# A change to a kernel

A Trainium2 kernel in raw Bass. Each change is traced through the code before it is run; then its result is given, and at the end why.

## The inputs

From the reference program:

~~~python
kernel_name = 'mk_dlrm_tower_d1_rec_r8_3e640b'
~~~

The reference program's inputs, by name, type and shape:

~~~text
dense_ctx: float32 [2048, 16]
ids: int32 [2048, 32]
tbl_0: float32 [1250, 64]
tbl_1: float32 [1250, 64]
tbl_2: float32 [1000, 64]
tbl_3: float32 [12500, 64]
tbl_4: float32 [125000, 64]
tbl_5: float32 [1250, 64]
tbl_6: float32 [1000, 64]
tbl_7: float32 [1250, 64]
tbl_8: float32 [1250, 64]
tbl_9: float32 [125000, 64]
tbl_10: float32 [1000, 64]
tbl_11: float32 [12500, 64]
tbl_12: float32 [1000, 64]
tbl_13: float32 [1000, 64]
tbl_14: float32 [125000, 64]
tbl_15: float32 [1000, 64]
tbl_16: float32 [1000, 64]
tbl_17: float32 [12500, 64]
tbl_18: float32 [1250, 64]
tbl_19: float32 [1000, 64]
tbl_20: float32 [12500, 64]
tbl_21: float32 [1000, 64]
tbl_22: float32 [1250, 64]
tbl_23: float32 [1000, 64]
tbl_24: float32 [1000, 64]
tbl_25: float32 [1000, 64]
tbl_26: float32 [1250, 64]
tbl_27: float32 [1250, 64]
tbl_28: float32 [12500, 64]
tbl_29: float32 [12500, 64]
tbl_30: float32 [1000, 64]
tbl_31: float32 [1000, 64]
W_top1: float32 [512, 512]
b_top1: float32 [512]
W_top2: float32 [512, 256]
b_top2: float32 [256]
W_top3: float32 [256, 1]
L0_rec_kernel: float32 [64, 496, 64]
~~~

## The kernel

This version passes the check below.

~~~python
from contextlib import ExitStack
import numpy as np
import concourse.bass as bass
from concourse import mybir
F32 = mybir.dt.float32
F32R = mybir.dt.float32r
I32 = mybir.dt.int32
U32 = mybir.dt.uint32
ALU = mybir.AluOpType
ACT = mybir.ActivationFunctionType
BATCH, FIELDS, DIM, DENSE = 2048, 32, 64, 16
H1, H2 = 512, 256
PAIRS = FIELDS * (FIELDS - 1) // 2
PHASES = FIELDS // 2
N = 256
SUBS = N // 128
TILES = BATCH // N
K_COLS = PAIRS * DIM
PIECE = 1024
PIECES = K_COLS // PIECE
Z_BLOCKS = (PAIRS + DENSE) // 128
H1_BLOCKS, H2_BLOCKS = H1 // 128, H2 // 128
MLP_STEPS = H1_BLOCKS + H2_BLOCKS + 1
MLP_AT = {2: 0, 4: 1, 6: 2, 8: 3, 10: 4, 12: 5, 14: 6}
STAGE_SLOTS = 8
MOVING_SLOTS = 4
T_SLOTS = 2
PROD_SLOTS = 3
REDUCE_LAG = 2
K_SLOTS = 3
def plan():
    k_order, at = [], {}
    for m in range(PHASES):
        for k in range(m):
            for c in (2 * m, 2 * m + 1):
                for r in (2 * k, 2 * k + 1):
                    at[(r, c)] = len(k_order) * DIM
                    k_order.append((r, c))
        at[(2 * m, 2 * m + 1)] = len(k_order) * DIM
        k_order.append((2 * m, 2 * m + 1))
    items = []
    for m in range(PHASES):
        for k in range(0, m - 1, 2):
            chunks = [(at[(2 * kk, c)], 2 * DIM, c) for kk in (k, k + 1) for c in (2 * m, 2 * m + 1)]
            items.append({"m": m, "k": k, "tail": None, "chunks": chunks})
        if m % 2:
            chunks = [(at[(2 * m - 2, c)], 2 * DIM, c) for c in (2 * m, 2 * m + 1)]
            chunks += [(at[(2 * n, 2 * n + 1)], DIM, 2 * n + 1) for n in (m - 1, m)]
            items.append({"m": m, "k": m - 1, "tail": m // 2, "chunks": chunks})
    def pair_row(r, c):
        return r * (FIELDS - 1) - r * (r - 1) // 2 + c - r - 1
    z_rows = [None] * (PAIRS + DENSE)
    per_block = len(items) // Z_BLOCKS
    for i, item in enumerate(items):
        for q, (_, columns, c) in enumerate(item["chunks"]):
            row = 128 * (i // per_block) + 32 * q + 2 * (i % per_block)
            if columns == DIM:
                z_rows[row] = pair_row(c - 1, c)
                z_rows[row + 1] = PAIRS + 2 * item["tail"] + q - 2
            else:
                k = item["k"] + (q // 2 if item["tail"] is None else 0)
                z_rows[row] = pair_row(2 * k, c)
                z_rows[row + 1] = pair_row(2 * k + 1, c)
    assert sorted(z_rows) == list(range(PAIRS + DENSE))
    return [pair_row(r, c) for r, c in k_order], items, z_rows
K_ORDER, ITEM_LIST, Z_ROWS = plan()
ITEMS = len(ITEM_LIST)
ITEMS_PER_BLOCK = ITEMS // Z_BLOCKS
FIRST_ITEM = [next(i for i, x in enumerate(ITEM_LIST) if x["m"] >= m) for m in range(PHASES)]
LAST_ITEM = [max(i for i, x in enumerate(ITEM_LIST) if x["m"] == m | 1) for m in range(PHASES)]
TAIL_ITEM = [i for i, x in enumerate(ITEM_LIST) if x["tail"] is not None]
LAST_USE = [FIRST_ITEM[PHASES - 1] + k // 2 for k in range(PHASES - 1)] + [ITEMS - 1]
EARLY = 4
PREPARE = {i: [] for i in range(ITEMS + 1)}
for _p in range(EARLY, PHASES):
    PREPARE[FIRST_ITEM[_p - EARLY + 1]].append((0, _p))
for _p in range(EARLY - 1):
    PREPARE[FIRST_ITEM[PHASES - 1] + 3 + _p].append((1, _p))
PREPARE[ITEMS].append((1, EARLY - 1))
def last_piece(i):
    return max(col + width - 1 for col, width, _ in ITEM_LIST[i]["chunks"]) // PIECE
K_LEAD = 4
K_AT = {i: [] for i in range(ITEMS)}
for _piece in range(PIECES):
    _first = next(i for i in range(ITEMS) if last_piece(i) >= _piece)
    K_AT[max(0, _first - K_LEAD)].append(_piece)
def wait_count(engine, semaphore, count):
    if isinstance(count, int) and count <= 0:
        return
    engine.wait_ge(semaphore, count)
def dlrm_tower(nc, ids, tables, kernel, w1, b1, w2, b2, w3, dense, sel_in, ident_in, y_out):
    ctx = ExitStack()
    with ctx:
        def sb(name, shape, dt=F32):
            return ctx.enter_context(nc.sbuf_tensor(name, shape, dt))
        def sem(name):
            return ctx.enter_context(nc.semaphore(name))
        k_halves = sb("k_halves", [128, K_COLS], F32R)
        stage = sb("stage", [128, STAGE_SLOTS, SUBS, 2 * DIM])
        e_t = sb("e_t", [128, PHASES, N])
        split = sb("split", [128, 2, 2, N], F32R)
        moving = sb("moving", [128, MOVING_SLOTS, 2, 2, N], F32R)
        prod = sb("prod", [128, PROD_SLOTS, 4, N])
        tail_prod = sb("tail_prod", [128, 2, 2, N])
        k_raw = sb("k_raw", [128, K_SLOTS, PIECE])
        w1_sb = k_raw[:, 0:2, :].rearrange("p a (b n) -> p (a b) n", n=H1)
        w2_sb = k_raw[:, 2, :].rearrange("p (b n) -> p b n", n=H2)
        z_sb = sb("z_sb", [128, Z_BLOCKS, N])
        h1_sb = sb("h1_sb", [128, H1_BLOCKS, N])
        y_sb = h1_sb[0:1, 0, :]
        h2_sb = sb("h2_sb", [128, H2_BLOCKS, N])
        w3_sb = sb("w3_sb", [128, H2_BLOCKS])
        b1_sb = sb("b1_sb", [128, H1_BLOCKS])
        b2_sb = sb("b2_sb", [128, H2_BLOCKS])
        sel = sb("sel", [128, 62])
        ident = sb("ident", [128, 128])
        idx = sb("idx", [128, 2, 32], I32)
        t_ps = ctx.enter_context(nc.psum_tensor("t_ps", [128, T_SLOTS, 4, N], F32))
        z_ps = ctx.enter_context(nc.psum_tensor("z_ps", [128, 2, 512], F32))
        e_ps = ctx.enter_context(nc.psum_tensor("e_ps", [128, 512], F32))
        mlp_ps = ctx.enter_context(nc.psum_tensor("mlp_ps", [128, 512], F32))
        consts_loaded = sem("consts_loaded")
        mlp_weights_loaded = sem("mlp_weights_loaded")
        k_loaded = [sem(f"k_loaded{s}") for s in range(K_SLOTS)]
        k_rounded = sem("k_rounded")
        k_prepared = sem("k_prepared")
        tail_zeroed = sem("tail_zeroed")
        idx_loaded = [sem(f"idx_loaded{h}") for h in range(2)]
        gathered = [sem(f"gathered{s}") for s in range(STAGE_SLOTS)]
        transposed = sem("transposed")
        upper_ready = sem("upper_ready")
        split_ready = sem("split_ready")
        moving_ready = [sem(f"moving_ready{s}") for s in range(MOVING_SLOTS)]
        dense_loaded = [sem(f"dense_loaded{s}") for s in range(2)]
        item_formed = sem("item_formed")
        item_multiplied = sem("item_multiplied")
        item_summed = sem("item_summed")
        z_stored = sem("z_stored")
        mlp_formed = sem("mlp_formed")
        mlp_stored = sem("mlp_stored")
        y_written = sem("y_written")
        slots_granted = sem("slots_granted")
        pairs_seen = sem("pairs_seen")
        def all_tiles(engine, tile):
            tile(0, True, False)
            with engine.Fori(1, TILES - 1) as t:
                tile(t, False, False)
            tile(TILES - 1, False, True)
        block = ctx.enter_context(nc.Block())
        @block.gpsimd
        def _(pool):
            half_pairs = PHASES // 2
            def load_idx(t, half):
                for s in range(STAGE_SLOTS):
                    wait_count(pool, gathered[s], (t * 2 + half - 1) * 64)
                pool.dma_start(idx[:, half, :], ids[t, half]).then_inc(idx_loaded[half], 16)
            def tile(t, first, last):
                for p in range(PHASES):
                    half = p // half_pairs
                    if p % half_pairs == 0:
                        pool.wait_ge(idx_loaded[half], (t + 1) * 16)
                    wait_count(pool, transposed, t * PHASES + p - STAGE_SLOTS + 1)
                    pool.sem_inc(slots_granted, 1)
                    for field in range(2):
                        for sub in range(SUBS):
                            column = (p % half_pairs) * 4 + 2 * field + sub
                            pool.indirect_dma_start(
                                stage[:, p % STAGE_SLOTS, sub, field * DIM:(field + 1) * DIM], None,
                                tables[2 * p + field],
                                bass.IndirectOffsetOnAxis(
                                    ap=idx[:, half, column:column + 1].bitcast(U32), axis=0),
                            ).then_inc(gathered[p % STAGE_SLOTS], 16)
                    if p == half_pairs - 1:
                        load_idx(t, 1)
                    if p == PHASES - 1 and not last:
                        load_idx(t + 1, 0)
            load_idx(0, 0)
            all_tiles(pool, tile)
        @block.sync
        def _(sp):
            def load_k(piece):
                if piece >= K_SLOTS:
                    sp.wait_ge(k_prepared, piece - K_SLOTS + 1)
                for half in range(2):
                    sp.dma_start(k_raw[64 * half:64 * half + 64, piece % K_SLOTS, :],
                                 kernel[:, piece * PIECE:(piece + 1) * PIECE]
                                 ).then_inc(k_loaded[piece % K_SLOTS], 16)
            def spread(t, p):
                pairs_split = t * PHASES + p + 1
                before = t if p >= MOVING_SLOTS else t - 1
                items_formed = before * ITEMS + LAST_ITEM[p - MOVING_SLOTS] + 1
                sp.wait_ge(split_ready, pairs_split)
                sp.sem_inc(pairs_seen, 1)
                wait_count(sp, item_formed, items_formed)
                for field in range(2):
                    for half in range(2):
                        sp.dma_start(
                            moving[64 * half:64 * half + 64, p % MOVING_SLOTS, field].bitcast(F32),
                            split[64 * field:64 * field + 64, p % 2].bitcast(F32),
                        ).then_inc(moving_ready[p % MOVING_SLOTS], 16)
            def load_dense(t, tail):
                if tail >= 2:
                    sp.wait_ge(item_summed, t * ITEMS + TAIL_ITEM[tail - 2] + 1)
                else:
                    wait_count(sp, item_summed, t * ITEMS)
                sp.dma_start(tail_prod[DIM:DIM + 1, tail % 2], dense[t, tail]
                             ).then_inc(dense_loaded[tail % 2], 16)
            def tile(t, first, last):
                for i in range(ITEMS + 1):
                    if first and i < ITEMS:
                        for piece in K_AT[i]:
                            if piece + K_SLOTS < PIECES:
                                load_k(piece + K_SLOTS)
                            elif piece == PIECES - 1:
                                sp.wait_ge(k_prepared, PIECES)
                                sp.dma_start(w1_sb, w1).then_inc(mlp_weights_loaded, 16)
                                sp.dma_start(w2_sb, w2).then_inc(mlp_weights_loaded, 16)
                    for ahead, p in PREPARE[i]:
                        if not (last and ahead):
                            spread(t + ahead, p)
                    for tail in range(2, len(TAIL_ITEM)):
                        if i == TAIL_ITEM[tail - 2] + REDUCE_LAG + 1:
                            load_dense(t, tail)
                if not last:
                    load_dense(t + 1, 0)
                    load_dense(t + 1, 1)
            for piece in range(K_SLOTS):
                load_k(piece)
            sp.wait_ge(tail_zeroed, 1)
            load_dense(0, 0)
            load_dense(0, 1)
            for p in range(EARLY):
                spread(0, p)
            all_tiles(sp, tile)
        @block.tensor
        def _(pe):
            def transpose_pair(t, p):
                g = t * PHASES + p
                uses = 2 * t + p // STAGE_SLOTS + 1
                pe.wait_ge(gathered[p % STAGE_SLOTS], uses * 64)
                wait_count(pe, upper_ready, g)
                for sub in range(SUBS):
                    last = nc.tensor.transpose(e_ps[:, sub * 128:(sub + 1) * 128],
                                               stage[:, p % STAGE_SLOTS, sub, :], ident[:])
                last.then_inc(transposed, 1)
            def form(t, i, first):
                item = ITEM_LIST[i]
                if first:
                    pe.wait_ge(k_prepared, last_piece(i) + 1)
                for m in sorted({c // 2 for _, _, c in item["chunks"]}):
                    pe.wait_ge(moving_ready[m % MOVING_SLOTS],
                               (t * (PHASES // MOVING_SLOTS) + m // MOVING_SLOTS + 1) * 64)
                wait_count(pe, item_multiplied, t * ITEMS + i - T_SLOTS + 1)
                for q, (col, width, c) in enumerate(item["chunks"]):
                    for half in range(2):
                        last = nc.tensor.matmul(
                            t_ps[0:width, i % T_SLOTS, q, :], k_halves[:, col:col + width],
                            moving[:, (c // 2) % MOVING_SLOTS, c % 2, half, :],
                            start=(half == 0), stop=(half == 1))
                last.then_inc(item_formed, 1)
            def sum_item(t, i):
                item = ITEM_LIST[i]
                blk, s = divmod(i, ITEMS_PER_BLOCK)
                pe.wait_ge(item_multiplied, t * ITEMS + i + 1)
                if item["tail"] is not None:
                    tail = item["tail"]
                    pe.wait_ge(dense_loaded[tail % 2], (t * (len(TAIL_ITEM) // 2) + tail // 2 + 1) * 16)
                if s == 0:
                    wait_count(pe, z_stored, t * Z_BLOCKS + blk - 1)
                for q, (_, width, _) in enumerate(item["chunks"]):
                    source = (prod[:, i % PROD_SLOTS, q, :] if width == 2 * DIM
                              else tail_prod[:, item["tail"] % 2, q - 2, :])
                    last = nc.tensor.matmul(
                        z_ps[32 * q:32 * q + 32, blk % 2, 0:N], sel[:, 30 - 2 * s:62 - 2 * s], source,
                        start=(s == 0), stop=(s == ITEMS_PER_BLOCK - 1))
                last.then_inc(item_summed, 1)
            def mlp_step(t, n):
                if n == 0:
                    pe.wait_ge(mlp_weights_loaded, 32)
                    pe.wait_ge(z_stored, (t + 1) * Z_BLOCKS)
                else:
                    pe.wait_ge(mlp_stored, t * MLP_STEPS + n)
                if n < H1_BLOCKS:
                    out, source, blocks = mlp_ps[:, 0:N], z_sb, Z_BLOCKS
                    weights = w1_sb[:, :, n * 128:(n + 1) * 128]
                elif n < MLP_STEPS - 1:
                    j = n - H1_BLOCKS
                    out, source, blocks = mlp_ps[:, 0:N], h1_sb, H1_BLOCKS
                    weights = w2_sb[:, :, j * 128:(j + 1) * 128]
                else:
                    out, source, blocks = mlp_ps[0:1, 0:N], h2_sb, H2_BLOCKS
                    weights = w3_sb[:].unsqueeze(2)
                for b in range(blocks):
                    last = nc.tensor.matmul(out, weights[:, b, :], source[:, b, :], start=(b == 0),
                                            stop=(b == blocks - 1))
                last.then_inc(mlp_formed, 1)
            def tile(t, first, last):
                for i in range(ITEMS + 1):
                    for ahead, p in PREPARE[i]:
                        if not (last and ahead):
                            transpose_pair(t + ahead, p)
                    if i < ITEMS:
                        form(t, i, first)
                        if i in MLP_AT and not first:
                            mlp_step(t - 1, MLP_AT[i])
                        if i >= REDUCE_LAG:
                            sum_item(t, i - REDUCE_LAG)
                for i in range(ITEMS - REDUCE_LAG, ITEMS):
                    sum_item(t, i)
            pe.wait_ge(consts_loaded, 5 * 16)
            for p in range(EARLY):
                transpose_pair(0, p)
            all_tiles(pe, tile)
            for n in range(MLP_STEPS):
                mlp_step(TILES - 1, n)
        @block.vector
        def _(dve):
            def k_lower(piece):
                dve.wait_ge(k_rounded, piece + 1)
                cols = slice(piece * PIECE, (piece + 1) * PIECE)
                nc.vector.tensor_tensor(k_halves[64:128, cols], k_raw[64:128, piece % K_SLOTS, :],
                                        k_halves[64:128, cols], ALU.subtract).then_inc(k_prepared, 1)
            def e_lower(t, p):
                dve.wait_ge(upper_ready, t * PHASES + p + 1)
                nc.vector.tensor_tensor(split[:, p % 2, 1, :], e_t[:, p, :], split[:, p % 2, 0, :],
                                        ALU.subtract).then_inc(split_ready, 1)
            def multiply(t, i):
                item = ITEM_LIST[i]
                k, slot = item["k"], i % T_SLOTS
                dve.wait_ge(item_formed, t * ITEMS + i + 1)
                wait_count(dve, item_summed, t * ITEMS + i - PROD_SLOTS + 1)
                if item["tail"] is None:
                    last = nc.vector.tensor_tensor(
                        prod[:, i % PROD_SLOTS].rearrange("p (k f) n -> p k f n", k=2),
                        t_ps[:, slot].rearrange("p (k f) n -> p k f n", k=2),
                        e_t[:, k:k + 2, :].unsqueeze(2).to_broadcast([128, 2, 2, N]), ALU.mult)
                else:
                    nc.vector.tensor_tensor(
                        prod[:, i % PROD_SLOTS, 0:2, :], t_ps[:, slot, 0:2, :],
                        e_t[:, k:k + 1, :].to_broadcast([128, 2, N]), ALU.mult)
                    last = nc.vector.tensor_tensor(
                        tail_prod[0:DIM, item["tail"] % 2], t_ps[0:DIM, slot, 2:4, :],
                        e_t[0:DIM, k:k + 2, :], ALU.mult)
                last.then_inc(item_multiplied, 1)
            def tile(t, first, last):
                for i in range(ITEMS + 1):
                    if i < ITEMS:
                        if first:
                            for piece in K_AT[i]:
                                k_lower(piece)
                        multiply(t, i)
                    for ahead, p in PREPARE[i]:
                        if not (last and ahead):
                            e_lower(t + ahead, p)
            nc.vector.memset(tail_prod[:], 0.0).then_inc(tail_zeroed, 1)
            dve.wait_ge(tail_zeroed, 1)
            for p in range(EARLY):
                e_lower(0, p)
            all_tiles(dve, tile)
        @block.scalar
        def _(act):
            def k_upper(piece):
                act.wait_ge(k_loaded[piece % K_SLOTS], (piece // K_SLOTS + 1) * 32)
                nc.scalar.copy(k_halves[:, piece * PIECE:(piece + 1) * PIECE],
                               k_raw[:, piece % K_SLOTS, :]).then_inc(k_rounded, 1)
            def e_upper(t, p):
                g = t * PHASES + p
                act.wait_ge(transposed, g + 1)
                if not isinstance(t, int) or t > 0:
                    act.wait_ge(item_multiplied, (t - 1) * ITEMS + LAST_USE[p] + 1)
                nc.scalar.copy(e_t[:, p, :], e_ps[:, 0:N])
                if p >= 2 or not isinstance(t, int) or t > 0:
                    act.wait_ge(moving_ready[(p - 2) % MOVING_SLOTS],
                                (t * (PHASES // MOVING_SLOTS) + (p - 2) // MOVING_SLOTS + 1) * 64)
                nc.scalar.copy(split[:, p % 2, 0, :], e_ps[:, 0:N]).then_inc(upper_ready, 1)
            def store_z(t, blk):
                act.wait_ge(item_summed, t * ITEMS + (blk + 1) * ITEMS_PER_BLOCK)
                nc.scalar.copy(z_sb[:, blk, :], z_ps[:, blk % 2, 0:N]).then_inc(z_stored, 1)
            def mlp_step(t, n):
                act.wait_ge(mlp_formed, t * MLP_STEPS + n + 1)
                if n < H1_BLOCKS:
                    nc.scalar.activation(h1_sb[:, n, :], mlp_ps[:, 0:N], ACT.Relu,
                                         bias=b1_sb[:, n:n + 1]).then_inc(mlp_stored, 1)
                elif n < MLP_STEPS - 1:
                    j = n - H1_BLOCKS
                    nc.scalar.activation(h2_sb[:, j, :], mlp_ps[:, 0:N], ACT.Relu,
                                         bias=b2_sb[:, j:j + 1]).then_inc(mlp_stored, 1)
                else:
                    nc.scalar.copy(y_sb, mlp_ps[0:1, 0:N]).then_inc(mlp_stored, 1)
                    act.wait_ge(mlp_stored, (t + 1) * MLP_STEPS)
                    act.dma_start(y_out[t], y_sb).then_inc(y_written, 16)
            def tile(t, first, last):
                for i in range(ITEMS + 1):
                    if first and i < ITEMS:
                        for piece in K_AT[i]:
                            k_upper(piece)
                    for ahead, p in PREPARE[i]:
                        if not (last and ahead):
                            e_upper(t + ahead, p)
                    if i in MLP_AT and not first:
                        mlp_step(t - 1, MLP_AT[i])
                    blk, s = divmod(i - REDUCE_LAG, ITEMS_PER_BLOCK)
                    if s == 0 and blk > 0:
                        store_z(t, blk - 1)
                store_z(t, Z_BLOCKS - 1)
                if not first:
                    act.wait_ge(y_written, t * 16)
            act.dma_start(ident[:], ident_in).then_inc(consts_loaded, 16)
            act.dma_start(sel[:], sel_in).then_inc(consts_loaded, 16)
            act.dma_start(w3_sb[:], w3).then_inc(consts_loaded, 16)
            act.dma_start(b1_sb[:], b1).then_inc(consts_loaded, 16)
            act.dma_start(b2_sb[:], b2).then_inc(consts_loaded, 16)
            act.wait_ge(consts_loaded, 5 * 16)
            for p in range(EARLY):
                e_upper(0, p)
            all_tiles(act, tile)
            for n in range(MLP_STEPS):
                mlp_step(TILES - 1, n)
            act.wait_ge(y_written, TILES * 16)
def kernel(**inputs):
    import concourse.bacc as bacc
    from concourse.bass_utils import run_bass_kernel_spmd
    nc = bacc.Bacc("TRN2", target_bir_lowering=False, num_devices=1)
    arrays = {}
    def give(name, array):
        array = np.ascontiguousarray(array)
        arrays[name] = array
        return nc.dram_tensor(name, array.shape, mybir.dt.from_np(array.dtype),
                              kind="ExternalInput").ap()
    ids = np.asarray(inputs["ids"]).reshape(TILES, SUBS, 128, 2, PHASES // 2, 2)
    ids = give("ids_in", ids.transpose(0, 3, 2, 4, 5, 1).reshape(TILES, 2, 128, 32))
    tables = [give(f"table_{f}", inputs[f"tbl_{f}"]) for f in range(FIELDS)]
    k = give("kernel_in", np.asarray(inputs["L0_rec_kernel"])[:, K_ORDER, :].reshape(DIM, K_COLS))
    w1 = give("w1_in", np.asarray(inputs["W_top1"])[Z_ROWS].reshape(Z_BLOCKS, 128, H1).transpose(1, 0, 2))
    b1 = give("b1_in", np.asarray(inputs["b_top1"]).reshape(H1_BLOCKS, 128).T)
    w2 = give("w2_in", np.asarray(inputs["W_top2"]).reshape(H1_BLOCKS, 128, H2).transpose(1, 0, 2))
    b2 = give("b2_in", np.asarray(inputs["b_top2"]).reshape(H2_BLOCKS, 128).T)
    w3 = give("w3_in", np.asarray(inputs["W_top3"]).reshape(H2_BLOCKS, 128).T)
    dense = np.asarray(inputs["dense_ctx"]).reshape(TILES, N, DENSE // 2, 2)
    dense = give("dense_in", dense.transpose(0, 2, 3, 1).reshape(TILES, DENSE // 2, 1, 2, N))
    sel = np.zeros((128, 62), np.float32)
    sel[0:64, 30] = 1.0
    sel[64:128, 31] = 1.0
    sel = give("sel_in", sel)
    ident = give("ident_in", np.eye(128, dtype=np.float32))
    y = nc.dram_tensor("y_out", (TILES, 1, N), F32, kind="ExternalOutput").ap()
    dlrm_tower(nc, ids, tables, k, w1, b1, w2, b2, w3, dense, sel, ident, y)
    result = run_bass_kernel_spmd(nc, [arrays], core_ids=[0])
    return result.results[0]["y_out"].reshape(BATCH, 1)
~~~

## The check

Each version is built for the chip and then run in the instruction-level simulator with its race detector on. The run must end, and the outputs must be finite and agree with the reference within bounds. A version can fail by a data race, a semaphore race, a deadlock, NaN or inf, wrong values, a read of memory that it has not written, or a refusal by the build. The simulator fills memory that was never written with NaN and refuses most reads of bytes that still belong to an earlier tile.

## Change 1, to the kernel above

~~~diff
--- before.py
+++ after.py
@@ -21,12 +21,12 @@
 Z_BLOCKS = (PAIRS + DENSE) // 128
 H1_BLOCKS, H2_BLOCKS = H1 // 128, H2 // 128
 MLP_STEPS = H1_BLOCKS + H2_BLOCKS + 1
-MLP_AT = {2: 0, 4: 1, 6: 2, 8: 3, 10: 4, 12: 5, 14: 6}
+MLP_AT = {2: 0, 3: 1, 4: 2, 5: 3, 6: 4, 7: 5, 8: 6}
 STAGE_SLOTS = 8
 MOVING_SLOTS = 4
 T_SLOTS = 2
 PROD_SLOTS = 3
-REDUCE_LAG = 2
+SUM_LAG = 3
 K_SLOTS = 3
 def plan():
     k_order, at = [], {}
@@ -199,10 +199,8 @@
                             split[64 * field:64 * field + 64, p % 2].bitcast(F32),
                         ).then_inc(moving_ready[p % MOVING_SLOTS], 16)
             def load_dense(t, tail):
-                if tail >= 2:
-                    sp.wait_ge(item_summed, t * ITEMS + TAIL_ITEM[tail - 2] + 1)
-                else:
-                    wait_count(sp, item_summed, t * ITEMS)
+                before = t if tail >= 2 else t - 1
+                wait_count(sp, item_summed, before * ITEMS + TAIL_ITEM[tail - 2] + 1)
                 sp.dma_start(tail_prod[DIM:DIM + 1, tail % 2], dense[t, tail]
                              ).then_inc(dense_loaded[tail % 2], 16)
             def tile(t, first, last):
@@ -219,11 +217,12 @@
                         if not (last and ahead):
                             spread(t + ahead, p)
                     for tail in range(2, len(TAIL_ITEM)):
-                        if i == TAIL_ITEM[tail - 2] + REDUCE_LAG + 1:
+                        if i == TAIL_ITEM[tail - 2] + SUM_LAG:
                             load_dense(t, tail)
+                    if i == 2 and not first:
+                        load_dense(t, 1)
                 if not last:
                     load_dense(t + 1, 0)
-                    load_dense(t + 1, 1)
             for piece in range(K_SLOTS):
                 load_k(piece)
             sp.wait_ge(tail_zeroed, 1)
@@ -274,6 +273,13 @@
                         z_ps[32 * q:32 * q + 32, blk % 2, 0:N], sel[:, 30 - 2 * s:62 - 2 * s], source,
                         start=(s == 0), stop=(s == ITEMS_PER_BLOCK - 1))
                 last.then_inc(item_summed, 1)
+            def sum_two(t, i, first):
+                if i >= 0:
+                    sum_item(t, i)
+                    sum_item(t, i + 1)
+                elif not first:
+                    sum_item(t - 1, ITEMS + i)
+                    sum_item(t - 1, ITEMS + i + 1)
             def mlp_step(t, n):
                 if n == 0:
                     pe.wait_ge(mlp_weights_loaded, 32)
@@ -301,16 +307,17 @@
                             transpose_pair(t + ahead, p)
                     if i < ITEMS:
                         form(t, i, first)
+                        if i == 0:
+                            sum_two(t, -2, first)
+                        elif i % 2 and i > 1:
+                            sum_two(t, i - SUM_LAG, first)
                         if i in MLP_AT and not first:
                             mlp_step(t - 1, MLP_AT[i])
-                        if i >= REDUCE_LAG:
-                            sum_item(t, i - REDUCE_LAG)
-                for i in range(ITEMS - REDUCE_LAG, ITEMS):
-                    sum_item(t, i)
             pe.wait_ge(consts_loaded, 5 * 16)
             for p in range(EARLY):
                 transpose_pair(0, p)
             all_tiles(pe, tile)
+            sum_two(TILES, -2, False)
             for n in range(MLP_STEPS):
                 mlp_step(TILES - 1, n)
         @block.vector
@@ -328,7 +335,7 @@
                 item = ITEM_LIST[i]
                 k, slot = item["k"], i % T_SLOTS
                 dve.wait_ge(item_formed, t * ITEMS + i + 1)
-                wait_count(dve, item_summed, t * ITEMS + i - PROD_SLOTS + 1)
+                wait_count(dve, item_summed, t * ITEMS + (i - PROD_SLOTS + 1 if i else 0))
                 if item["tail"] is None:
                     last = nc.vector.tensor_tensor(
                         prod[:, i % PROD_SLOTS].rearrange("p (k f) n -> p k f n", k=2),
@@ -399,10 +406,11 @@
                             e_upper(t + ahead, p)
                     if i in MLP_AT and not first:
                         mlp_step(t - 1, MLP_AT[i])
-                    blk, s = divmod(i - REDUCE_LAG, ITEMS_PER_BLOCK)
+                    blk, s = divmod(i - SUM_LAG + 1, ITEMS_PER_BLOCK)
                     if s == 0 and blk > 0:
                         store_z(t, blk - 1)
-                store_z(t, Z_BLOCKS - 1)
+                    elif s == 0 and not first:
+                        store_z(t - 1, Z_BLOCKS - 1)
                 if not first:
                     act.wait_ge(y_written, t * 16)
             act.dma_start(ident[:], ident_in).then_inc(consts_loaded, 16)
@@ -414,6 +422,7 @@
             for p in range(EARLY):
                 e_upper(0, p)
             all_tiles(act, tile)
+            store_z(TILES - 1, Z_BLOCKS - 1)
             for n in range(MLP_STEPS):
                 mlp_step(TILES - 1, n)
             act.wait_ge(y_written, TILES * 16)
~~~

### Trace

1. The diff, hunk by hunk.
- `MLP_AT` now places steps 0 to 6 at items 2 to 8 (semaphores `mlp_formed`, `mlp_stored`; bank `mlp_ps`). `REDUCE_LAG` gives way to `SUM_LAG = 3`.
- `load_dense`: one wait on `item_summed` using `TAIL_ITEM[tail - 2]`, guarding row 64 of `tail_prod`.
- sync `tile`: the trigger becomes `TAIL_ITEM[tail - 2] + SUM_LAG`; `load_dense(t, 1)` moves to i == 2 of its own tile.
- tensor: `sum_two` sums items in pairs; the last two sums of a tile move into the next tile (`z_ps`, `prod`, `tail_prod`), with a call after `all_tiles`.
- vector: the `item_summed` count for i == 0 changes.
- scalar: `store_z` of block 3 moves from the tile's end to an `elif` in the next tile, and after `all_tiles` for the last tile.

2. Constants. Items per m from 1 to 15 are 1,1,2,2,3,3,4,4,5,5,6,6,7,7,8, so `ITEMS` = 64. `Z_BLOCKS` = 512 / 128 = 4 and `ITEMS_PER_BLOCK` = 16. `TAIL_ITEM` = [0, 3, 8, 15, 24, 35, 48, 63]. `MLP_STEPS` = 4 + 2 + 1 = 7. TILES = 8. No use of `REDUCE_LAG` survives in the hunks: its uses in the sync, tensor and scalar programs are all replaced.

3. Is every item summed exactly once, in order? At i = 3 the tensor queue sums 0,1; at 5 it sums 2,3; at 33 it sums 30,31; at 63 it sums 60,61. The next tile at i = 0 sums `ITEMS - 2` and `ITEMS - 1`, that is 62,63. After the last tile, `sum_two(TILES, -2, False)` sums 62,63 of tile 7. Tile 0 at i = 0 does nothing. All 64 are covered.

4. Can vector and tensor block each other over this pairing? `multiply(t, i)` waits for `i - 2` sums of the tile. `multiply` 3 needs 1 sum, issued after `form` 3, which needs 2 multiplies; item 1's multiply needs no sum in tile 0. `multiply` 4 needs 2 sums, both issued at i = 3. In the middle, `multiply` 33 needs 31 sums; the pair 30,31 is issued after `form` 33, which needs 32 multiplies, and item 31's multiply needs 29 sums, supplied at i = 31 by the pair 28,29. At the end, `multiply` 63 needs 61 sums, supplied after `form` 63. The pairing advances.

5. Does `prod` survive the tile boundary? Item 63 uses slot 63 % 3 = 0, and the next tile's item 0 uses slot 0 too. `form(t, 0)` now precedes the sum of 63, so `item_formed` no longer covers that sum. The new count for i == 0 is `t * ITEMS`, which is 64 for tile 1 and means item 63 has been summed. Item 2 reuses item 62's slot 2 and follows the same wait; item 1 uses slot 1, last held by 61. The new expression orders all three.

6. Do the deferred sums wait on something behind them? In tile 1, `form(1, 0)` waits for `item_multiplied` 63, then sum 62 waits for 63 and sum 63 for 64. `multiply(0, 63)` needs 61 sums, already issued in tile 0. Then 64 sums exist and `multiply(1, 0)` proceeds.

7. Dense rows. For tail 0, index -2 gives 48, so the count is (t - 1) * 64 + 49: tail 6 shares slot 0 and is item 48. For tail 1, index -1 gives 63, count (t - 1) * 64 + 64: tail 7 in slot 1. At t = 0 these are -15 and 0, so no wait, and `tail_zeroed` was waited for. Tails 2 to 7 trigger at i = 3, 6, 11, 18, 27, 38 and wait for 1, 4, 9, 16, 25, 36 sums of the tile. The sync queue reaches `load_dense(1, 1)` at i = 2 with 64 sums obtainable from step 6, before item 3 (tail 1) needs the row. Each dense row is both guarded and supplied.

8. `z_ps`. Item 0 of tile 1 has s == 0 and waits for `z_stored` 1 * 4 + 0 - 1 = 3: block 2 left bank 0. Item 16 waits for 4: block 3 left bank 1. Tile 0's stores fall where i - 2 is 16, 32, 48, so at i = 18, 34, 50, for blocks 0, 1, 2. After tile 0, `z_stored` tops out at 3, since the old `store_z(t, Z_BLOCKS - 1)` at the tile's end is gone.

9. Where is block 3 of tile 0 stored? The scalar `tile(1, ...)` computes `divmod(i - SUM_LAG + 1, 16)`: i = 0 gives (-1, 14), i = 1 gives (-1, 15), i = 2 gives (0, 0). The `elif s == 0 and not first` fires at i = 2 and calls `store_z(0, 3)`.

10. What stands in front of it on the scalar queue? In the same i = 2 trip, `if i in MLP_AT and not first: mlp_step(t - 1, MLP_AT[i])` comes earlier, and `MLP_AT[2]` is 0. So `mlp_step(0, 0)` runs `act.wait_ge(mlp_formed, 1)` before the store is issued.

11. Who supplies `mlp_formed` 1? Only the tensor queue's `mlp_step(0, 0)`, at its own i = 2, and that starts with `pe.wait_ge(z_stored, (t + 1) * Z_BLOCKS)`, which is 4. The only increments of `z_stored` are in `store_z`; three have occurred and the fourth is behind the scalar wait. Scalar waits for tensor and tensor waits for scalar. The Trainium skill's page "Debugging Trainium Hangs" lists an unsatisfiable set of semaphore waits as one usual cause of a kernel-level hang, and this pair is one.

12. Could anything release it? The Trainium skill's PSUM page calls the ScalarE queue strict FIFO, so the store cannot overtake; a wait in the instruction stream holds what follows it. The `store_z(TILES - 1, ...)` after `all_tiles` is further behind. Both loops emit tile 1 inside `Fori` with `first` False, so every schedule meets the cycle on its first trip.

13. Does anything fail sooner, in tile 0? No MLP step runs there, and steps 4, 5, 7 and 8 close its buffers. The y path and the later `MLP_AT` positions lie beyond the blocked point. No new operand shape, dtype or engine use appears that the build would refuse.

14. Forecast: tile 0 completes except for its last two sums and block 3; early in tile 1 scalar holds at `mlp_formed` >= 1 and tensor at `z_stored` >= 4. This is certain on every schedule and no other fault was found ahead of it, so the run should stop in a deadlock.

Verdict before the run: it deadlocks (chance of passing: 2 in 100).

### Result

The version deadlocked.

~~~text
DeadlockException: Deadlock detected!
simulate(): machine quiescent with 22 timeline(s) still parked — deadlock:
  Core 0: ACT waits for PE, PE waits for ACT.
  The program has branches, so an instruction said to be still to come may never run.
  Core 0: ACT is stuck at I-6084 (Activation, kernel.py:389): mlp_formed (Sem131) is 0 and must be >= 1. PE I-2615 (Matmult, kernel.py:300) would add 1, but comes 3 instructions after I-2612, where PE is stuck; 20 more instructions would add to it.
  Core 0: PE is stuck at I-2612 (Matmult, kernel.py:300): z_stored (Sem130) is 3 and must be >= 4. ACT I-6088 (TensorCopy, kernel.py:385) would add 1, but comes 2 instructions after I-6084, where ACT is stuck; 8 more instructions would add to it.
  Core 0: DVE is stuck at I-5284 (EventSemaphore, just before kernel.py:345): item_formed (Sem127) is 67 and must be >= 68. PE I-2550 (Matmult, kernel.py:255) adds 1 on each pass of its loop, and PE is stuck in that loop at I-2612; 12
~~~

## Trying a fix

Steps 9 to 11 found it: ACT at I-6084 is the scalar `mlp_step`, `mlp_formed` 0 of 1; PE at I-2612 is the tensor one, `z_stored` 3 of 4. I-6088, the deferred store, must precede I-6084, so it goes before the scalar `mlp_step` call, with `MLP_AT` kept.

~~~diff
--- before.py
+++ after.py
@@ -405,6 +405,4 @@
                         if not (last and ahead):
                             e_upper(t + ahead, p)
-                    if i in MLP_AT and not first:
-                        mlp_step(t - 1, MLP_AT[i])
                     blk, s = divmod(i - SUM_LAG + 1, ITEMS_PER_BLOCK)
                     if s == 0 and blk > 0:
@@ -412,4 +410,6 @@
                     elif s == 0 and not first:
                         store_z(t - 1, Z_BLOCKS - 1)
+                    if i in MLP_AT and not first:
+                        mlp_step(t - 1, MLP_AT[i])
                 if not first:
                     act.wait_ge(y_written, t * 16)
~~~

The store needs 64 * t sums, which the tensor queue issues at item 0, before its `mlp_step`; `z_stored` then reaches 4 * t and the cycle is gone. Other stores fall at items 18, 34 and 50, after the last `MLP_AT` item 8, so their order is unchanged. The remaining risk is a fault in later tiles that the deadlock hid; the dense-row, `prod`, `mlp_ps` and y waits recount correctly. Chance of passing: 94 in 100.

The patched version passed the check.

The pass confirms that storing block 3 ahead of the scalar `mlp_step` at i = 2 cures the deadlock, and no fault behind it showed in the simulator; the patched version was not run on a chip. It adds no needless order, since tensor step 0 needs that store anyway, and keeps all of change 1. Starting `MLP_AT` at item 3 would also place the store first, but was not run.

## Why change 1 failed

The rule is that an engine's later instruction cannot release its own earlier wait. It comes from the code and the message; the Trainium skill's PSUM page calls the ScalarE queue strict FIFO. Before the change, the store at the end of a tile came ahead of every MLP step of the next tile. The waits are real semaphore waits, so a chip would hang too (not run there).

The trace in hindsight. The forecast was right, by the true cause. Steps 9 to 11 decided it, and they hold but for one word of step 11. The recount agrees for 64 items, the `TAIL_ITEM` list, the stores at i = 18, 34 and 50, and the dense counts 1, 4, 9, 16, 25 and 36. That word is "starts": the tensor `mlp_step(0, 0)` starts with `pe.wait_ge(mlp_weights_loaded, 32)`, and the `z_stored` wait comes second, which changes nothing in the cycle. The first run settles that tile 0's pairing and the deferred sums advance, since item 2 of tile 1 was formed. The patched version's pass supports steps 5, 7 and 8 in the simulator only.

To carry over. When an instruction that increments a semaphore is moved later on its engine, within a trip or past a loop boundary, compare its new place with every wait on the same engine that needs that increment, directly or through other engines.
